# A change to a kernel

A Trainium2 kernel in Tile. Each change is traced through the code before it is run; then its result is given, and at the end why.

## The inputs

From the reference program:

~~~python
kernel_name = 'mk_sandwich_d1_jaxref_r4_2e9ffb'
_drawn_inputs = setup_inputs
def setup_inputs(seed: int=0):
    np.random.seed(seed)
    _w = jnp.asarray
    def _L0_attn_setup():
        import math
        import jax, jax.numpy as jnp
        import numpy as np
        N_HEADS = 16
        D_EMBED = 256
        key = jax.random.key(seed)
        ks = jax.random.split(key, 5)
        b, l, d = (2, 512, D_EMBED)
        return {'x': jax.random.normal(ks[0], (b, l, d), dtype=jnp.float32), 'w_in': jax.random.normal(ks[1], (3 * d, d), dtype=jnp.float32) * 0.02, 'b_in': jax.random.normal(ks[2], (3 * d,), dtype=jnp.float32) * 0.02, 'w_out': jax.random.normal(ks[3], (d, d), dtype=jnp.float32) * 0.02, 'b_out': jax.random.normal(ks[4], (d,), dtype=jnp.float32) * 0.02}
    _L0_attn_in = _L0_attn_setup()
    def _L0_ffn_setup():
        import jax, jax.numpy as jnp
        import numpy as np
        B, S, D, F, E, R = (4, 512, 256, 1024, 8, 4)
        key = jax.random.key(seed)
        ks = jax.random.split(key, 8)
        s_in = 1.0 / np.sqrt(D)
        s_ff = 1.0 / np.sqrt(F)
        return {'hidden_states': jax.random.normal(ks[0], (B, S, D), jnp.float32), 'gate_W': jax.random.normal(ks[1], (E, D), jnp.float32) * s_in, 'gate_b': jnp.zeros((E,), jnp.float32), 'wi_W': jax.random.normal(ks[2], (F, D), jnp.float32) * s_in, 'wi_b': jnp.zeros((F,), jnp.float32), 'wo_W': jax.random.normal(ks[3], (D, F), jnp.float32) * s_ff, 'wo_b': jnp.zeros((D,), jnp.float32), 'lora_A': jax.random.normal(ks[4], (E, R, D), jnp.float32) * s_in, 'lora_B': jax.random.normal(ks[5], (E, F, R), jnp.float32) * 0.02}
    _L0_ffn_in = _L0_ffn_setup()
    _d = {'L0_attn_x': _L0_attn_in['x'], 'L0_attn_w_in': _L0_attn_in['w_in'], 'L0_attn_b_in': _L0_attn_in['b_in'], 'L0_attn_w_out': _L0_attn_in['w_out'], 'L0_attn_b_out': _L0_attn_in['b_out'], 'L0_ffn_gate_W': _L0_ffn_in['gate_W'], 'L0_ffn_gate_b': _L0_ffn_in['gate_b'], 'L0_ffn_wi_W': _L0_ffn_in['wi_W'], 'L0_ffn_wi_b': _L0_ffn_in['wi_b'], 'L0_ffn_wo_W': _L0_ffn_in['wo_W'], 'L0_ffn_wo_b': _L0_ffn_in['wo_b'], 'L0_ffn_lora_A': _L0_ffn_in['lora_A'], 'L0_ffn_lora_B': _L0_ffn_in['lora_B']}
    _x0 = _d['L0_attn_x']
    _d['L0_attn_x'] = jax.random.normal(jax.random.fold_in(jax.random.key(seed), 1), (8, 512, 256), dtype=_x0.dtype)
    del _x0
    return _d
def setup_inputs(seed=0):
    import zlib
    import numpy as np
    out = dict(_drawn_inputs(seed))
    spreads = {'L0_ffn_gate_b': (0.0, 0.1), 'L0_ffn_wi_b': (0.0, 0.1), 'L0_ffn_wo_b': (0.0, 0.1)}
    factors = {}
    for name, (base, spread) in spreads.items():
        noise = np.random.default_rng([zlib.crc32(name.encode()), seed]).standard_normal(out[name].shape)
        drawn = base * np.exp(spread * noise) if base else spread * noise
        out[name] = jnp.asarray(drawn.astype(out[name].dtype))
    for name, factor in factors.items():
        out[name] = (out[name] * factor).astype(out[name].dtype)
    return out
~~~

## The kernel

This version passes the check below.

~~~python
from contextlib import ExitStack
import numpy as np
import concourse.bass as bass
import concourse.tile as tile
from concourse import mybir
from concourse._compat import with_exitstack
from concourse.masks import make_identity
F32 = mybir.dt.float32
F32R = mybir.dt.float32r
AF = mybir.ActivationFunctionType
ALU = mybir.AluOpType
AX = mybir.AxisListType
P = 128
H = 16
HD = 16
NE = 8
R = 4
EPS = 1e-5
SCALE = 0.25
@with_exitstack
def kernel_body(
    ctx: ExitStack,
    tc: tile.TileContext,
    x: bass.AP,
    wqk: bass.AP,
    bqk: bass.AP,
    wv: bass.AP,
    bv: bass.AP,
    wout: bass.AP,
    bout: bass.AP,
    wga: bass.AP,
    gb: bass.AP,
    wi: bass.AP,
    lb: bass.AP,
    low: bass.AP,
    wo: bass.AP,
    wob: bass.AP,
    out: bass.AP,
):
    nc = tc.nc
    B, L, D = x.shape
    NC = L // P
    ND = D // P
    F = wi.shape[2]
    NF = F // P
    NG = 2
    NP = 4
    GA = NE + NE * R
    KL = lb.shape[0]
    ER = NE * R
    const = ctx.enter_context(tc.tile_pool(name="const", bufs=1))
    io = ctx.enter_context(tc.tile_pool(name="io", bufs=3))
    work = ctx.enter_context(tc.tile_pool(name="work", bufs=2))
    small = ctx.enter_context(tc.tile_pool(name="small", bufs=2))
    ps_s = ctx.enter_context(tc.tile_pool(name="ps_s", bufs=3, space=bass.MemoryType.PSUM))
    ps_w = ctx.enter_context(tc.tile_pool(name="ps_w", bufs=2, space=bass.MemoryType.PSUM))
    def f32(t):
        return t.bitcast(F32)
    xts = {}
    def load_x(b):
        xts[b] = io.tile([P, NC, D], F32, tag="xt", name=f"xt_{b}")
        nc.sync.dma_start(out=xts[b], in_=x[b].rearrange("(p c) d -> p c d", c=NC))
    def split(hi, lo, src, eng):
        if eng is nc.gpsimd:
            eng.tensor_scalar(hi, src, 1.0, 0.0, ALU.mult, ALU.add)
        else:
            eng.tensor_copy(hi, src)
        eng.tensor_tensor(lo, src, f32(hi), ALU.subtract)
    def flat(t):
        n = len(t.shape) - 1
        if n == 1:
            return t
        names = "abcdef"[:n]
        return t.rearrange(f"p {' '.join(names)} -> p ({' '.join(names)})")
    def weight(name, src, eng, scale=None):
        hi = const.tile(list(src.shape), F32R, tag=f"{name}h", name=f"{name}h")
        lo = const.tile(list(src.shape), F32R, tag=f"{name}l", name=f"{name}l")
        fs, fh, fl = flat(src), flat(hi), flat(lo)
        n = fs.shape[1]
        for i in range(0, n, 1024):
            m = min(1024, n - i)
            t = work.tile([P, 1024], F32, tag="tok", name=f"{name}_{i}")
            nc.sync.dma_start(out=t[:, :m], in_=fs[:, i : i + m])
            split(fh[:, i : i + m], fl[:, i : i + m], t[:, :m], eng)
        return hi, lo
    def on_all_partitions(name, src):
        t = const.tile([P, src.shape[0]], F32, tag=name, name=name)
        nc.sync.dma_start(out=t, in_=src.partition_broadcast(P))
        return t
    load_x(0)
    wqk_h = const.tile([P, ND, 2, NG, P], F32R, tag="wqkh", name="wqkh")
    wqk_l = const.tile([P, ND, 2, NG, P], F32R, tag="wqkl", name="wqkl")
    wqk_f = work.tile([P, ND, 2, NG, P], F32, tag="tok", name="wqk_f")
    for dc in range(ND):
        nc.sync.dma_start(out=wqk_f[:, dc], in_=wqk[:, dc])
    bqk_sb = const.tile([P, 2, NG], F32, tag="bqk", name="bqk")
    nc.sync.dma_start(out=bqk_sb, in_=bqk)
    for dc in range(ND):
        q_f, k_f = flat(wqk_f[:, dc, 0]), flat(wqk_f[:, dc, 1])
        nc.vector.tensor_scalar(q_f, q_f, SCALE, None, ALU.mult)
        split(flat(wqk_h[:, dc]), flat(wqk_l[:, dc]), flat(wqk_f[:, dc]), nc.vector)
    nc.vector.tensor_scalar(bqk_sb[:, 0], bqk_sb[:, 0], SCALE, None, ALU.mult)
    ident = const.tile([P, P], F32, tag="ident", name="ident")
    make_identity(nc, ident)
    mhalf = const.tile([P, NC], F32, tag="mhalf", name="mhalf")
    nc.gpsimd.memset(mhalf, -0.5)
    rank = const.tile([P, NE], F32, tag="rank", name="rank")
    for e in range(NE):
        nc.gpsimd.memset(rank[:, e : e + 1], float(NE - e))
    wv_h, wv_l = weight("wv", wv, nc.gpsimd)
    bv_sb = on_all_partitions("bv", bv)
    load_x(1)
    late = {}
    def late_weights():
        late["wout"] = weight("wout", wout, nc.gpsimd)
        late["bout"] = on_all_partitions("bout", bout)
        yield
        t = work.tile([P, ND, GA], F32, tag="tok", name="wga_f")
        nc.sync.dma_start(out=t, in_=wga)
        wga_hl = const.tile([P, ND, 2, GA], F32R, tag="wga", name="wga")
        nc.vector.tensor_copy(wga_hl[:, :, 0], t)
        nc.vector.tensor_tensor(wga_hl[:, :, 1], t, f32(wga_hl[:, :, 0]), ALU.subtract)
        late["wga"] = wga_hl
        late["gb"] = on_all_partitions("gb", gb)
        yield
        t = work.tile([P, F], F32, tag="tok", name="lb_f")
        nc.sync.dma_start(out=t[:KL], in_=lb)
        low_sb = const.tile([P, 1], F32, tag="low", name="low")
        nc.sync.dma_start(out=low_sb[:KL], in_=low)
        lbs = const.tile([P, F], F32R, tag="lbs", name="lbs")
        hi = work.tile([P, F], F32R, tag="ln", name="lb_h")
        nc.vector.tensor_copy(hi[:KL], t[:KL])
        nc.vector.scalar_tensor_tensor(
            lbs[:KL], f32(hi[:KL]), low_sb[:KL], t[:KL], ALU.mult, ALU.add
        )
        late["lbs"] = lbs
        yield
        late["wi"] = weight("wi", wi, nc.gpsimd)
        yield
        late["wo"] = weight("wo", wo, nc.gpsimd)
        late["wob"] = on_all_partitions("wob", wob)
        yield
    axs_sb = []
    for i in range(2):
        t = const.tile([P, L], F32R, tag=f"axs{i}", name=f"axs{i}")
        nc.vector.memset(f32(t[3 * ER : 4 * ER]), 1.0)
        axs_sb.append(t)
    def split_ps(hi, lo, ps, how, bias=None, relu=False):
        n = ps.shape[1]
        func = AF.Relu if relu else AF.Identity
        kw = {} if bias is None else {"bias": bias}
        if how == "A":
            nc.scalar.activation(hi, ps, func, **kw)
            if relu:
                nc.vector.scalar_tensor_tensor(lo, ps, 0.0, f32(hi), ALU.max, ALU.subtract)
            elif bias is None:
                nc.vector.tensor_tensor(lo, ps, f32(hi), ALU.subtract)
            else:
                nc.vector.scalar_tensor_tensor(lo, ps, bias, f32(hi), ALU.add, ALU.subtract)
        else:
            full = work.tile([P, L], F32, tag="full", name="full", bufs=3)
            nc.scalar.activation(full[:, :n], ps, func, **kw)
            nc.gpsimd.tensor_scalar(hi, full[:, :n], 1.0, 0.0, ALU.mult, ALU.add)
            nc.gpsimd.tensor_tensor(lo, full[:, :n], f32(hi), ALU.subtract)
    def layernorm(src, cs, name, tag="ln"):
        n = len(cs)
        st = small.tile([P, NC, nc.vector.BN_STATS_DIM], F32, tag="st", name=f"st_{name}")
        mv = small.tile([P, NC, nc.vector.BN_AGGR_DIM], F32, tag="mv", name=f"mv_{name}")
        for i, c in enumerate(cs):
            nc.vector.bn_stats(st[:, i, :], src[:, c, :])
            nc.vector.bn_aggr(mv[:, i, :], st[:, i, :])
        yield
        nr = small.tile([P, 2, NC], F32, tag="nr", name=f"nr_{name}")
        nc.gpsimd.tensor_scalar(nr[:, 1, :n], mv[:, :n, 1], 1.0, EPS, ALU.mult, ALU.add)
        nc.gpsimd.tensor_tensor(nr[:, 1, :n], nr[:, 1, :n], mhalf[:, :n], ALU.pow)
        nc.gpsimd.tensor_scalar(nr[:, 0, :n], mv[:, :n, 0], -1.0, 0.0, ALU.mult, ALU.add)
        dst = work.tile([P, NC, D], F32, tag=tag, name=f"ln_{name}")
        for i, c in enumerate(cs):
            nc.gpsimd.tensor_scalar(
                dst[:, c, :], src[:, c, :], nr[:, 0, i : i + 1], nr[:, 1, i : i + 1],
                ALU.add, ALU.mult,
            )
        yield
        return dst
    def transposed(src, cs, dc, name):
        ps = ps_w.tile([P, L], F32, tag="ps", name=f"pst_{name}_{dc}")
        for i, c in enumerate(cs):
            nc.tensor.transpose(
                ps[:, i * P : (i + 1) * P], src[:, c, dc * P : (dc + 1) * P], ident
            )
        return ps[:, : len(cs) * P]
    def three(ps, wh, wl, xh, xl, start=True, stop=True):
        terms = [
            (w, xx)
            for k in range(len(wh))
            for w, xx in ((wh[k], xh[k]), (wh[k], xl[k]), (wl[k], xh[k]))
        ]
        for i, (w, xx) in enumerate(terms):
            nc.tensor.matmul(
                ps, w, xx, start=start and i == 0, stop=stop and i == len(terms) - 1
            )
    state = [{} for _ in range(B)]
    def project(b):
        st = state[b]
        allc = list(range(NC))
        xn = yield from layernorm(xts[b], allc, f"x_{b}")
        xh = work.tile([P, ND, L], F32R, tag="xnh", name=f"xnh_{b}", bufs=1)
        xl = work.tile([P, ND, L], F32R, tag="xnl", name=f"xnl_{b}", bufs=1)
        for dc in range(ND):
            ps = transposed(xn, allc, dc, f"xn_{b}")
            split_ps(xh[:, dc, :], xl[:, dc, :], ps, HOW["xn"])
            yield
        xhs = [xh[:, dc, :] for dc in range(ND)]
        xls = [xl[:, dc, :] for dc in range(ND)]
        for g in range(NG):
            for t in range(2):
                ps = ps_w.tile([P, L], F32, tag="ps", name=f"psqk_{b}_{g}_{t}")
                three(
                    ps,
                    [wqk_h[:, dc, t, g, :] for dc in range(ND)],
                    [wqk_l[:, dc, t, g, :] for dc in range(ND)],
                    xhs, xls,
                )
                hl = work.tile([P, 2, L], F32R, tag="hl", name=f"hl_{b}_{g}_{t}")
                split_ps(
                    hl[:, 0, :], hl[:, 1, :], ps, HOW["qk"], bias=bqk_sb[:, t, g : g + 1]
                )
                rows = work.tile([P, NP, L], F32R, tag="rows", name=f"rows_{b}_{g}_{t}", bufs=4)
                for i in range(2 * NP):
                    head = f32(hl[HD * i : HD * (i + 1)])
                    for u in range(2):
                        src = (head[:, u : u + 1, :].to_broadcast([HD, 2, L]), head)[t]
                        r0 = 64 * (i % 2) + 32 * u
                        nc.sync.dma_start(
                            out=f32(rows[r0 : r0 + 32, i // 2, :]), in_=src
                        )
                st["qk"[t], g] = rows
                yield
        v = work.tile([P, NC, D], F32, tag="v", name=f"v_{b}")
        for c2 in range(NC // 2):
            ps = ps_w.tile([P, 2, D], F32, tag="ps", name=f"psv_{b}_{c2}")
            for i in range(2):
                cols = slice((2 * c2 + i) * P, (2 * c2 + i + 1) * P)
                three(
                    ps[:, i, :],
                    [a[:, cols] for a in xhs], [a[:, cols] for a in xls],
                    [wv_h[:, dc, :] for dc in range(ND)], [wv_l[:, dc, :] for dc in range(ND)],
                )
                yield
            nc.vector.tensor_tensor(
                v[:, 2 * c2 : 2 * c2 + 2, :], ps,
                bv_sb.unsqueeze(1).to_broadcast([P, 2, D]), ALU.add,
            )
        st["v"] = v
    def scores(b, order):
        st = state[b]
        if "esum" not in st:
            st["esum"] = work.tile([P, NC, H], F32, tag="esum", name=f"esum_{b}")
        esum = st["esum"]
        for g, c in order:
            q, k = st["q", g], st["k", g]
            for j in range(NP):
                sc = ps_s.tile([P, 2, L], F32, tag="sc", name=f"sc_{b}_{g}_{c}_{j}")
                for e in range(2):
                    r0 = 64 * e
                    nc.tensor.matmul(
                        sc[:, e, :],
                        q[r0 : r0 + 64, j, c * P : (c + 1) * P],
                        k[r0 : r0 + 64, j, :],
                        start=True, stop=True,
                    )
                nmax = small.tile([P, 2], F32, tag="nmax", name=f"nmax_{b}_{g}_{c}_{j}", bufs=6)
                nc.vector.tensor_reduce(nmax, sc, AX.X, ALU.max, negate=True)
                for e in range(2):
                    h = 8 * g + 2 * j + e
                    nc.scalar.activation(
                        sc[:, e, :], sc[:, e, :], AF.Exp, bias=nmax[:, e : e + 1],
                        accum_out=esum[:, c, h : h + 1],
                    )
                yield
    def attend_and_feed(b, cs):
        st = state[b]
        n = len(cs)
        c0, c1 = cs[0], cs[-1] + 1
        name = f"{b}_{c0}"
        esum, v = st["esum"][:, c0:c1, :], st["v"][:, c0:c1, :]
        asum = small.tile([P, NC, H], F32, tag="asum", name=f"asum_{name}")[:, :n, :]
        nc.vector.reciprocal(asum, esum)
        nc.vector.tensor_mul(asum, esum, asum)
        o = work.tile([P, NC, D], F32, tag="tok", name=f"o_{name}")[:, :n, :]
        nc.gpsimd.tensor_tensor(
            o.rearrange("p c (h d) -> p (c h) d", d=HD),
            v.rearrange("p c (h d) -> p (c h) d", d=HD),
            asum.rearrange("p c h -> p (c h)").unsqueeze(2).to_broadcast([P, n * H, HD]),
            ALU.mult,
        )
        yield
        oh = work.tile([P, ND, L], F32R, tag="oh", name=f"oh_{name}", bufs=1)
        ol = work.tile([P, ND, L], F32R, tag="ol", name=f"ol_{name}", bufs=1)
        rel = list(range(n))
        for dc in range(ND):
            ps = transposed(o, rel, dc, f"o_{name}")
            split_ps(oh[:, dc, : n * P], ol[:, dc, : n * P], ps, HOW["o"])
            yield
        wout_h, wout_l = late["wout"]
        y = work.tile([P, NC, D], F32, tag="tok", name=f"y_{name}")
        for c2 in range(n // 2):
            ps = ps_w.tile([P, 2, D], F32, tag="ps", name=f"psy_{name}_{c2}")
            for i in range(2):
                cols = slice((2 * c2 + i) * P, (2 * c2 + i + 1) * P)
                three(
                    ps[:, i, :],
                    [oh[:, dc, cols] for dc in range(ND)],
                    [ol[:, dc, cols] for dc in range(ND)],
                    [wout_h[:, dc, :] for dc in range(ND)],
                    [wout_l[:, dc, :] for dc in range(ND)],
                )
                yield
            nc.vector.tensor_tensor(
                y[:, 2 * c2 : 2 * c2 + 2, :], ps,
                late["bout"].unsqueeze(1).to_broadcast([P, 2, D]), ALU.add,
            )
        yn = yield from layernorm(y, rel, f"y_{name}")
        x1 = work.tile([P, NC, D], F32, tag="x1", name=f"x1_{name}")
        nc.gpsimd.tensor_tensor(x1[:, :n], xts[b][:, c0:c1], yn[:, :n], ALU.add)
        yield
        x2 = yield from layernorm(x1, rel, f"x1_{name}")
        xh = work.tile([P, ND, L], F32R, tag="x2h", name=f"x2h_{name}", bufs=1)
        xl = work.tile([P, ND, L], F32R, tag="x2l", name=f"x2l_{name}", bufs=1)
        for dc in range(ND):
            ps = transposed(x2, rel, dc, f"x2_{name}")
            split_ps(xh[:, dc, : n * P], xl[:, dc, : n * P], ps, HOW["x2"])
            yield
        wga_hl = late["wga"]
        psg = ps_w.tile([P, NC, 2, GA], F32, tag="ps", name=f"psg_{name}")
        for c in range(n):
            cols = slice(c * P, (c + 1) * P)
            for dc in range(ND):
                nc.tensor.matmul(
                    psg[:, c], xh[:, dc, cols], wga_hl[:, dc], start=(dc == 0), stop=False
                )
                nc.tensor.matmul(
                    psg[:, c, 0], xl[:, dc, cols], wga_hl[:, dc, 0],
                    start=False, stop=(dc == ND - 1),
                )
        yield
        ga = small.tile([P, NC, GA], F32, tag="ga", name=f"ga_{name}")[:, :n]
        nc.vector.tensor_reduce(ga, psg[:, :n].rearrange("p c t m -> p c m t"), AX.X, ALU.add)
        lg = small.tile([P, NC, NE], F32, tag="lg", name=f"lg_{name}")[:, :n]
        nc.vector.tensor_add(
            lg, ga[:, :, :NE], late["gb"].unsqueeze(1).to_broadcast([P, n, NE])
        )
        best = small.tile([P, NC], F32, tag="best", name=f"best_{name}")[:, :n]
        nc.vector.tensor_reduce(best, lg, AX.X, ALU.max)
        nc.vector.tensor_tensor(
            lg, lg, best.unsqueeze(2).to_broadcast([P, n, NE]), ALU.is_equal
        )
        nc.vector.tensor_mul(lg, lg, rank.unsqueeze(1).to_broadcast([P, n, NE]))
        first = small.tile([P, NC], F32, tag="first", name=f"first_{name}")[:, :n]
        nc.vector.tensor_reduce(first, lg, AX.X, ALU.max)
        nc.vector.tensor_tensor(
            lg, lg, first.unsqueeze(2).to_broadcast([P, n, NE]), ALU.is_equal
        )
        ax = small.tile([P, NC, ER], F32, tag="ax", name=f"ax_{name}")[:, :n]
        nc.vector.tensor_tensor(
            ax.rearrange("p c (e r) -> p c e r", r=R),
            ga[:, :, NE:].rearrange("p c (e r) -> p c e r", r=R),
            lg.unsqueeze(3).to_broadcast([P, n, NE, R]),
            ALU.mult,
        )
        ax3 = small.tile([P, NC, 3, ER], F32R, tag="ax3", name=f"ax3_{name}", bufs=2)[:, :n]
        nc.vector.tensor_copy(ax3[:, :, 0], ax)
        nc.vector.tensor_copy(ax3[:, :, 1], ax)
        nc.vector.tensor_tensor(ax3[:, :, 2], ax, f32(ax3[:, :, 0]), ALU.subtract)
        yield
        psa = ps_w.tile([P, L], F32, tag="ps", name=f"psa_{name}")
        for c in range(n):
            nc.tensor.transpose(
                psa[: 3 * ER, c * P : (c + 1) * P],
                f32(ax3[:, c]).rearrange("p t m -> p (t m)"), ident,
            )
        axs = axs_sb[b % 2]
        nc.scalar.activation(axs[: 3 * ER, : n * P], psa[: 3 * ER, : n * P], AF.Copy)
        yield
        (wi_h, wi_l), (wo_h, wo_l), lbs = late["wi"], late["wo"], late["lbs"]
        z = work.tile([P, NC, D], F32, tag="tok", name=f"z_{name}")
        for half in range(n // 2):
            toks = slice(half * 2 * P, (half + 1) * 2 * P)
            hh, hl = [], []
            for f2 in range(NF // 2):
                ps = ps_w.tile([P, 2, 2 * P], F32, tag="ps", name=f"psh_{name}_{half}_{f2}")
                for i in range(2):
                    fs = slice((2 * f2 + i) * P, (2 * f2 + i + 1) * P)
                    three(
                        ps[:, i, :],
                        [wi_h[:, dc, fs] for dc in range(ND)],
                        [wi_l[:, dc, fs] for dc in range(ND)],
                        [xh[:, dc, toks] for dc in range(ND)],
                        [xl[:, dc, toks] for dc in range(ND)],
                        stop=False,
                    )
                    nc.tensor.matmul(
                        ps[:, i, :], lbs[:KL, fs], axs[:KL, toks], start=False, stop=True
                    )
                    yield
                a = work.tile([P, 2, 2 * P], F32R, tag="hTh", name=f"hTh_{name}_{half}_{f2}", bufs=5)
                c = work.tile([P, 2, 2 * P], F32R, tag="hTl", name=f"hTl_{name}_{half}_{f2}", bufs=5)
                split_ps(
                    a.rearrange("p i t -> p (i t)"), c.rearrange("p i t -> p (i t)"),
                    ps.rearrange("p i t -> p (i t)"), HOW["h"], relu=True,
                )
                for i in range(2):
                    hh.append(a[:, i])
                    hl.append(c[:, i])
            yield
            ps = ps_w.tile([P, 2, D], F32, tag="ps", name=f"psz_{name}_{half}")
            for i in range(2):
                cols = slice(i * P, (i + 1) * P)
                for f0 in range(0, NF, 2):
                    three(
                        ps[:, i, :],
                        [hh[f][:, cols] for f in range(f0, f0 + 2)],
                        [hl[f][:, cols] for f in range(f0, f0 + 2)],
                        [wo_h[:, f, :] for f in range(f0, f0 + 2)],
                        [wo_l[:, f, :] for f in range(f0, f0 + 2)],
                        start=(f0 == 0), stop=(f0 == NF - 2),
                    )
                    yield
            nc.vector.tensor_tensor(
                z[:, 2 * half : 2 * half + 2, :], ps,
                late["wob"].unsqueeze(1).to_broadcast([P, 2, D]), ALU.add,
            )
        zn = yield from layernorm(z, rel, f"z_{name}")
        res = work.tile([P, NC, D], F32, tag="res", name=f"res_{name}", bufs=1)
        nc.gpsimd.tensor_tensor(res[:, :n], x1[:, :n], zn[:, :n], ALU.add)
        nc.sync.dma_start(
            out=out[b].rearrange("(p c) d -> p c d", c=NC)[:, c0:c1], in_=res[:, :n]
        )
        yield
    for _ in project(0):
        pass
    def beside(b):
        if b + 2 < B:
            load_x(b + 2)
        if b == 0:
            yield from late_weights()
        if b + 1 < B:
            yield from project(b + 1)
        if b > 0:
            yield from attend_and_feed(b - 1, list(range(NC)))
    def run(steps, filler, ratio):
        owed = 0.0
        for _ in steps:
            owed += ratio
            while owed >= 1:
                owed -= 1
                next(filler, None)
    for b in range(B):
        filler = beside(b)
        if b < B - 1:
            run(scores(b, [(g, c) for g in range(NG) for c in range(NC)]), filler, RATIO)
        else:
            run(scores(b, [(g, c) for g in range(NG) for c in range(2)]), filler, 2 * RATIO)
            for _ in filler:
                pass
            filler = attend_and_feed(b, [0, 1])
            run(scores(b, [(g, c) for g in range(NG) for c in range(2, 4)]), filler, RATIO)
        for _ in filler:
            pass
    for _ in attend_and_feed(B - 1, [2, 3]):
        pass
HOW = {"xn": "A", "qk": "B", "o": "B", "x2": "A", "h": "B"}
RATIO = 2.0
def _k_major(w):
    n, k = w.shape
    return w.T.reshape(k // P, P, n).transpose(1, 0, 2)
def _laid_out(L0_attn_x, L0_attn_w_in, L0_attn_b_in, L0_attn_w_out, L0_attn_b_out,
              L0_ffn_gate_W, L0_ffn_gate_b, L0_ffn_wi_W, L0_ffn_wi_b, L0_ffn_wo_W, L0_ffn_wo_b,
              L0_ffn_lora_A, L0_ffn_lora_B):
    D = L0_attn_x.shape[-1]
    F = L0_ffn_wi_W.shape[0]
    w_in = L0_attn_w_in.reshape(H, 3, HD, D)
    b_in = L0_attn_b_in.reshape(H, 3, HD)
    wqk = w_in[:, :2].swapaxes(0, 1)
    bqk = b_in[:, :2].swapaxes(0, 1).reshape(2, 2, P)
    lb = L0_ffn_lora_B.transpose(0, 2, 1).reshape(-1, F)
    low = np.zeros((3 * NE * R + 2, 1), np.float32)
    low[NE * R : 2 * NE * R] = -1
    low[-1] = -1
    return {
        "x": L0_attn_x,
        "wqk": _k_major(wqk.reshape(-1, D)).reshape(P, D // P, 2, 2, P),
        "bqk": bqk.transpose(2, 0, 1),
        "wv": _k_major(w_in[:, 2].reshape(-1, D)),
        "bv": b_in[:, 2].reshape(-1),
        "wout": _k_major(L0_attn_w_out),
        "bout": L0_attn_b_out,
        "wga": _k_major(np.concatenate([L0_ffn_gate_W, L0_ffn_lora_A.reshape(-1, D)])),
        "gb": L0_ffn_gate_b,
        "wi": _k_major(L0_ffn_wi_W),
        "lb": np.concatenate([lb, lb, lb, L0_ffn_wi_b[None], L0_ffn_wi_b[None]]),
        "low": low,
        "wo": _k_major(L0_ffn_wo_W),
        "wob": L0_ffn_wo_b,
    }
def kernel(**inputs):
    import concourse.bacc as bacc
    from concourse.bass_utils import run_bass_kernel_spmd
    nc = bacc.Bacc("TRN2", target_bir_lowering=False, num_devices=1)
    arrays, args = {}, []
    for name, a in _laid_out(**{k: np.asarray(v) for k, v in inputs.items()}).items():
        a = np.ascontiguousarray(a)
        arrays[f"in_{name}"] = a
        args.append(
            nc.dram_tensor(
                f"in_{name}", a.shape, mybir.dt.from_np(a.dtype), kind="ExternalInput"
            ).ap()
        )
    args.append(
        nc.dram_tensor("out", arrays["in_x"].shape, F32, kind="ExternalOutput").ap()
    )
    with tile.TileContext(nc) as tc:
        kernel_body(tc, *args)
    return run_bass_kernel_spmd(nc, [arrays], core_ids=[0]).results[0]["out"]
~~~

## The check

Each version is built for the chip and then run in the instruction-level simulator with its race detector on. The run must end, and the outputs must be finite and agree with the reference within bounds. A version can fail by a data race, a semaphore race, a deadlock, NaN or inf, wrong values, a read of memory that it has not written, or a refusal by the build. The simulator fills memory that was never written with NaN and refuses most reads of bytes that still belong to an earlier tile. Tile gives a tile its slot at its first write; tiles of one tag take their slots in the order in which the code first writes them, while other ready work may be reordered; a deadlock over slots is found when the kernel is built.

## Change 1, to the kernel above

~~~diff
--- before.py
+++ after.py
@@ -51,6 +51,7 @@
     const = ctx.enter_context(tc.tile_pool(name="const", bufs=1))
     io = ctx.enter_context(tc.tile_pool(name="io", bufs=3))
     work = ctx.enter_context(tc.tile_pool(name="work", bufs=2))
+    unit = ctx.enter_context(tc.tile_pool(name="unit", bufs=2))
     small = ctx.enter_context(tc.tile_pool(name="small", bufs=2))
     ps_s = ctx.enter_context(tc.tile_pool(name="ps_s", bufs=3, space=bass.MemoryType.PSUM))
     ps_w = ctx.enter_context(tc.tile_pool(name="ps_w", bufs=2, space=bass.MemoryType.PSUM))
@@ -79,7 +80,7 @@
         n = fs.shape[1]
         for i in range(0, n, 1024):
             m = min(1024, n - i)
-            t = work.tile([P, 1024], F32, tag="tok", name=f"{name}_{i}")
+            t = work.tile([P, 1024], F32, tag="xn", name=f"{name}_{i}")
             nc.sync.dma_start(out=t[:, :m], in_=fs[:, i : i + m])
             split(fh[:, i : i + m], fl[:, i : i + m], t[:, :m], eng)
         return hi, lo
@@ -90,7 +91,7 @@
     load_x(0)
     wqk_h = const.tile([P, ND, 2, NG, P], F32R, tag="wqkh", name="wqkh")
     wqk_l = const.tile([P, ND, 2, NG, P], F32R, tag="wqkl", name="wqkl")
-    wqk_f = work.tile([P, ND, 2, NG, P], F32, tag="tok", name="wqk_f")
+    wqk_f = work.tile([P, ND, 2, NG, P], F32, tag="xn", name="wqk_f")
     for dc in range(ND):
         nc.sync.dma_start(out=wqk_f[:, dc], in_=wqk[:, dc])
     bqk_sb = const.tile([P, 2, NG], F32, tag="bqk", name="bqk")
@@ -115,7 +116,7 @@
         late["wout"] = weight("wout", wout, nc.gpsimd)
         late["bout"] = on_all_partitions("bout", bout)
         yield
-        t = work.tile([P, ND, GA], F32, tag="tok", name="wga_f")
+        t = work.tile([P, ND, GA], F32, tag="xn", name="wga_f")
         nc.sync.dma_start(out=t, in_=wga)
         wga_hl = const.tile([P, ND, 2, GA], F32R, tag="wga", name="wga")
         nc.vector.tensor_copy(wga_hl[:, :, 0], t)
@@ -123,12 +124,12 @@
         late["wga"] = wga_hl
         late["gb"] = on_all_partitions("gb", gb)
         yield
-        t = work.tile([P, F], F32, tag="tok", name="lb_f")
+        t = work.tile([P, F], F32, tag="xn", name="lb_f")
         nc.sync.dma_start(out=t[:KL], in_=lb)
         low_sb = const.tile([P, 1], F32, tag="low", name="low")
         nc.sync.dma_start(out=low_sb[:KL], in_=low)
         lbs = const.tile([P, F], F32R, tag="lbs", name="lbs")
-        hi = work.tile([P, F], F32R, tag="ln", name="lb_h")
+        hi = work.tile([P, F], F32R, tag="xn", name="lb_h")
         nc.vector.tensor_copy(hi[:KL], t[:KL])
         nc.vector.scalar_tensor_tensor(
             lbs[:KL], f32(hi[:KL]), low_sb[:KL], t[:KL], ALU.mult, ALU.add
@@ -142,11 +143,10 @@
         yield
     axs_sb = []
     for i in range(2):
-        t = const.tile([P, L], F32R, tag=f"axs{i}", name=f"axs{i}")
+        t = const.tile([P, 2 * P], F32R, tag=f"axs{i}", name=f"axs{i}")
         nc.vector.memset(f32(t[3 * ER : 4 * ER]), 1.0)
         axs_sb.append(t)
     def split_ps(hi, lo, ps, how, bias=None, relu=False):
-        n = ps.shape[1]
         func = AF.Relu if relu else AF.Identity
         kw = {} if bias is None else {"bias": bias}
         if how == "A":
@@ -158,37 +158,37 @@
             else:
                 nc.vector.scalar_tensor_tensor(lo, ps, bias, f32(hi), ALU.add, ALU.subtract)
         else:
-            full = work.tile([P, L], F32, tag="full", name="full", bufs=3)
-            nc.scalar.activation(full[:, :n], ps, func, **kw)
-            nc.gpsimd.tensor_scalar(hi, full[:, :n], 1.0, 0.0, ALU.mult, ALU.add)
-            nc.gpsimd.tensor_tensor(lo, full[:, :n], f32(hi), ALU.subtract)
-    def layernorm(src, cs, name, tag="ln"):
-        n = len(cs)
+            full = work.tile(list(ps.shape), F32, tag="full", name="full", bufs=3)
+            nc.scalar.activation(full, ps, func, **kw)
+            nc.gpsimd.tensor_scalar(hi, full, 1.0, 0.0, ALU.mult, ALU.add)
+            nc.gpsimd.tensor_tensor(lo, full, f32(hi), ALU.subtract)
+    def layernorm(src, n, pool, tag, name):
         st = small.tile([P, NC, nc.vector.BN_STATS_DIM], F32, tag="st", name=f"st_{name}")
         mv = small.tile([P, NC, nc.vector.BN_AGGR_DIM], F32, tag="mv", name=f"mv_{name}")
-        for i, c in enumerate(cs):
-            nc.vector.bn_stats(st[:, i, :], src[:, c, :])
-            nc.vector.bn_aggr(mv[:, i, :], st[:, i, :])
+        for c in range(n):
+            nc.vector.bn_stats(st[:, c, :], src[:, c, :])
+            nc.vector.bn_aggr(mv[:, c, :], st[:, c, :])
         yield
         nr = small.tile([P, 2, NC], F32, tag="nr", name=f"nr_{name}")
         nc.gpsimd.tensor_scalar(nr[:, 1, :n], mv[:, :n, 1], 1.0, EPS, ALU.mult, ALU.add)
         nc.gpsimd.tensor_tensor(nr[:, 1, :n], nr[:, 1, :n], mhalf[:, :n], ALU.pow)
         nc.gpsimd.tensor_scalar(nr[:, 0, :n], mv[:, :n, 0], -1.0, 0.0, ALU.mult, ALU.add)
-        dst = work.tile([P, NC, D], F32, tag=tag, name=f"ln_{name}")
-        for i, c in enumerate(cs):
+        dst = pool.tile([P, n, D], F32, tag=tag, name=f"ln_{name}")
+        for c in range(n):
             nc.gpsimd.tensor_scalar(
-                dst[:, c, :], src[:, c, :], nr[:, 0, i : i + 1], nr[:, 1, i : i + 1],
+                dst[:, c, :], src[:, c, :], nr[:, 0, c : c + 1], nr[:, 1, c : c + 1],
                 ALU.add, ALU.mult,
             )
         yield
         return dst
-    def transposed(src, cs, dc, name):
-        ps = ps_w.tile([P, L], F32, tag="ps", name=f"pst_{name}_{dc}")
-        for i, c in enumerate(cs):
-            nc.tensor.transpose(
-                ps[:, i * P : (i + 1) * P], src[:, c, dc * P : (dc + 1) * P], ident
-            )
-        return ps[:, : len(cs) * P]
+    def transposed(src, name):
+        ps = ps_w.tile([P, ND, 2 * P], F32, tag="ps", name=f"pst_{name}")
+        for dc in range(ND):
+            for c in range(2):
+                nc.tensor.transpose(
+                    ps[:, dc, c * P : (c + 1) * P], src[:, c, dc * P : (dc + 1) * P], ident
+                )
+        return ps
     def three(ps, wh, wl, xh, xl, start=True, stop=True):
         terms = [
             (w, xx)
@@ -202,13 +202,13 @@
     state = [{} for _ in range(B)]
     def project(b):
         st = state[b]
-        allc = list(range(NC))
-        xn = yield from layernorm(xts[b], allc, f"x_{b}")
+        xn = yield from layernorm(xts[b], NC, work, "xn", f"x_{b}")
         xh = work.tile([P, ND, L], F32R, tag="xnh", name=f"xnh_{b}", bufs=1)
         xl = work.tile([P, ND, L], F32R, tag="xnl", name=f"xnl_{b}", bufs=1)
-        for dc in range(ND):
-            ps = transposed(xn, allc, dc, f"xn_{b}")
-            split_ps(xh[:, dc, :], xl[:, dc, :], ps, HOW["xn"])
+        for h in range(2):
+            ps = transposed(xn[:, 2 * h : 2 * h + 2], f"xn_{b}_{h}")
+            toks = slice(h * 2 * P, (h + 1) * 2 * P)
+            split_ps(xh[:, :, toks], xl[:, :, toks], ps, HOW["xn"])
             yield
         xhs = [xh[:, dc, :] for dc in range(ND)]
         xls = [xl[:, dc, :] for dc in range(ND)]
@@ -278,62 +278,55 @@
                         accum_out=esum[:, c, h : h + 1],
                     )
                 yield
-    def attend_and_feed(b, cs):
+    def attend_and_feed(b, half):
         st = state[b]
-        n = len(cs)
-        c0, c1 = cs[0], cs[-1] + 1
-        name = f"{b}_{c0}"
-        esum, v = st["esum"][:, c0:c1, :], st["v"][:, c0:c1, :]
-        asum = small.tile([P, NC, H], F32, tag="asum", name=f"asum_{name}")[:, :n, :]
+        name = f"{b}_{half}"
+        cs = slice(2 * half, 2 * half + 2)
+        esum, v = st["esum"][:, cs, :], st["v"][:, cs, :]
+        asum = small.tile([P, 2, H], F32, tag="asum", name=f"asum_{name}")
         nc.vector.reciprocal(asum, esum)
         nc.vector.tensor_mul(asum, esum, asum)
-        o = work.tile([P, NC, D], F32, tag="tok", name=f"o_{name}")[:, :n, :]
+        o = unit.tile([P, 2, D], F32, tag="o", name=f"o_{name}")
         nc.gpsimd.tensor_tensor(
             o.rearrange("p c (h d) -> p (c h) d", d=HD),
             v.rearrange("p c (h d) -> p (c h) d", d=HD),
-            asum.rearrange("p c h -> p (c h)").unsqueeze(2).to_broadcast([P, n * H, HD]),
+            asum.rearrange("p c h -> p (c h)").unsqueeze(2).to_broadcast([P, 2 * H, HD]),
             ALU.mult,
         )
         yield
-        oh = work.tile([P, ND, L], F32R, tag="oh", name=f"oh_{name}", bufs=1)
-        ol = work.tile([P, ND, L], F32R, tag="ol", name=f"ol_{name}", bufs=1)
-        rel = list(range(n))
-        for dc in range(ND):
-            ps = transposed(o, rel, dc, f"o_{name}")
-            split_ps(oh[:, dc, : n * P], ol[:, dc, : n * P], ps, HOW["o"])
+        ps = transposed(o, f"o_{name}")
+        oh = unit.tile([P, ND, 2 * P], F32R, tag="oh", name=f"oh_{name}")
+        ol = unit.tile([P, ND, 2 * P], F32R, tag="ol", name=f"ol_{name}")
+        split_ps(flat(oh), flat(ol), flat(ps), HOW["o"])
+        yield
+        wout_h, wout_l = late["wout"]
+        y = unit.tile([P, 2, D], F32, tag="y", name=f"y_{name}")
+        ps = ps_w.tile([P, 2, D], F32, tag="ps", name=f"psy_{name}")
+        for i in range(2):
+            cols = slice(i * P, (i + 1) * P)
+            three(
+                ps[:, i, :],
+                [oh[:, dc, cols] for dc in range(ND)],
+                [ol[:, dc, cols] for dc in range(ND)],
+                [wout_h[:, dc, :] for dc in range(ND)],
+                [wout_l[:, dc, :] for dc in range(ND)],
+            )
             yield
-        wout_h, wout_l = late["wout"]
-        y = work.tile([P, NC, D], F32, tag="tok", name=f"y_{name}")
-        for c2 in range(n // 2):
-            ps = ps_w.tile([P, 2, D], F32, tag="ps", name=f"psy_{name}_{c2}")
-            for i in range(2):
-                cols = slice((2 * c2 + i) * P, (2 * c2 + i + 1) * P)
-                three(
-                    ps[:, i, :],
-                    [oh[:, dc, cols] for dc in range(ND)],
-                    [ol[:, dc, cols] for dc in range(ND)],
-                    [wout_h[:, dc, :] for dc in range(ND)],
-                    [wout_l[:, dc, :] for dc in range(ND)],
-                )
-                yield
-            nc.vector.tensor_tensor(
-                y[:, 2 * c2 : 2 * c2 + 2, :], ps,
-                late["bout"].unsqueeze(1).to_broadcast([P, 2, D]), ALU.add,
-            )
-        yn = yield from layernorm(y, rel, f"y_{name}")
-        x1 = work.tile([P, NC, D], F32, tag="x1", name=f"x1_{name}")
-        nc.gpsimd.tensor_tensor(x1[:, :n], xts[b][:, c0:c1], yn[:, :n], ALU.add)
-        yield
-        x2 = yield from layernorm(x1, rel, f"x1_{name}")
-        xh = work.tile([P, ND, L], F32R, tag="x2h", name=f"x2h_{name}", bufs=1)
-        xl = work.tile([P, ND, L], F32R, tag="x2l", name=f"x2l_{name}", bufs=1)
-        for dc in range(ND):
-            ps = transposed(x2, rel, dc, f"x2_{name}")
-            split_ps(xh[:, dc, : n * P], xl[:, dc, : n * P], ps, HOW["x2"])
-            yield
+        nc.vector.tensor_tensor(
+            y, ps, late["bout"].unsqueeze(1).to_broadcast([P, 2, D]), ALU.add
+        )
+        x1 = yield from layernorm(y, 2, unit, "x1", f"y_{name}")
+        nc.gpsimd.tensor_tensor(x1, xts[b][:, cs], x1, ALU.add)
+        yield
+        x2 = yield from layernorm(x1, 2, unit, "x2", f"x1_{name}")
+        ps = transposed(x2, f"x2_{name}")
+        xh = unit.tile([P, ND, 2 * P], F32R, tag="x2h", name=f"x2h_{name}")
+        xl = unit.tile([P, ND, 2 * P], F32R, tag="x2l", name=f"x2l_{name}")
+        split_ps(flat(xh), flat(xl), flat(ps), HOW["x2"])
+        yield
         wga_hl = late["wga"]
-        psg = ps_w.tile([P, NC, 2, GA], F32, tag="ps", name=f"psg_{name}")
-        for c in range(n):
+        psg = ps_w.tile([P, 2, 2, GA], F32, tag="ps", name=f"psg_{name}")
+        for c in range(2):
             cols = slice(c * P, (c + 1) * P)
             for dc in range(ND):
                 nc.tensor.matmul(
@@ -344,133 +337,140 @@
                     start=False, stop=(dc == ND - 1),
                 )
         yield
-        ga = small.tile([P, NC, GA], F32, tag="ga", name=f"ga_{name}")[:, :n]
-        nc.vector.tensor_reduce(ga, psg[:, :n].rearrange("p c t m -> p c m t"), AX.X, ALU.add)
-        lg = small.tile([P, NC, NE], F32, tag="lg", name=f"lg_{name}")[:, :n]
+        ga = small.tile([P, 2, GA], F32, tag="ga", name=f"ga_{name}")
+        nc.vector.tensor_reduce(ga, psg.rearrange("p c t m -> p c m t"), AX.X, ALU.add)
+        lg = small.tile([P, 2, NE], F32, tag="lg", name=f"lg_{name}")
         nc.vector.tensor_add(
-            lg, ga[:, :, :NE], late["gb"].unsqueeze(1).to_broadcast([P, n, NE])
-        )
-        best = small.tile([P, NC], F32, tag="best", name=f"best_{name}")[:, :n]
+            lg, ga[:, :, :NE], late["gb"].unsqueeze(1).to_broadcast([P, 2, NE])
+        )
+        best = small.tile([P, 2], F32, tag="best", name=f"best_{name}")
         nc.vector.tensor_reduce(best, lg, AX.X, ALU.max)
         nc.vector.tensor_tensor(
-            lg, lg, best.unsqueeze(2).to_broadcast([P, n, NE]), ALU.is_equal
-        )
-        nc.vector.tensor_mul(lg, lg, rank.unsqueeze(1).to_broadcast([P, n, NE]))
-        first = small.tile([P, NC], F32, tag="first", name=f"first_{name}")[:, :n]
+            lg, lg, best.unsqueeze(2).to_broadcast([P, 2, NE]), ALU.is_equal
+        )
+        nc.vector.tensor_mul(lg, lg, rank.unsqueeze(1).to_broadcast([P, 2, NE]))
+        first = small.tile([P, 2], F32, tag="first", name=f"first_{name}")
         nc.vector.tensor_reduce(first, lg, AX.X, ALU.max)
         nc.vector.tensor_tensor(
-            lg, lg, first.unsqueeze(2).to_broadcast([P, n, NE]), ALU.is_equal
-        )
-        ax = small.tile([P, NC, ER], F32, tag="ax", name=f"ax_{name}")[:, :n]
+            lg, lg, first.unsqueeze(2).to_broadcast([P, 2, NE]), ALU.is_equal
+        )
+        ax = small.tile([P, 2, ER], F32, tag="ax", name=f"ax_{name}")
         nc.vector.tensor_tensor(
             ax.rearrange("p c (e r) -> p c e r", r=R),
             ga[:, :, NE:].rearrange("p c (e r) -> p c e r", r=R),
-            lg.unsqueeze(3).to_broadcast([P, n, NE, R]),
+            lg.unsqueeze(3).to_broadcast([P, 2, NE, R]),
             ALU.mult,
         )
-        ax3 = small.tile([P, NC, 3, ER], F32R, tag="ax3", name=f"ax3_{name}", bufs=2)[:, :n]
+        ax3 = small.tile([P, 2, 3, ER], F32R, tag="ax3", name=f"ax3_{name}")
         nc.vector.tensor_copy(ax3[:, :, 0], ax)
         nc.vector.tensor_copy(ax3[:, :, 1], ax)
         nc.vector.tensor_tensor(ax3[:, :, 2], ax, f32(ax3[:, :, 0]), ALU.subtract)
         yield
-        psa = ps_w.tile([P, L], F32, tag="ps", name=f"psa_{name}")
-        for c in range(n):
+        psa = ps_w.tile([P, 2 * P], F32, tag="ps", name=f"psa_{name}")
+        for c in range(2):
             nc.tensor.transpose(
                 psa[: 3 * ER, c * P : (c + 1) * P],
                 f32(ax3[:, c]).rearrange("p t m -> p (t m)"), ident,
             )
-        axs = axs_sb[b % 2]
-        nc.scalar.activation(axs[: 3 * ER, : n * P], psa[: 3 * ER, : n * P], AF.Copy)
+        axs = axs_sb[half]
+        nc.scalar.activation(axs[: 3 * ER], psa[: 3 * ER], AF.Copy)
         yield
         (wi_h, wi_l), (wo_h, wo_l), lbs = late["wi"], late["wo"], late["lbs"]
-        z = work.tile([P, NC, D], F32, tag="tok", name=f"z_{name}")
-        for half in range(n // 2):
-            toks = slice(half * 2 * P, (half + 1) * 2 * P)
-            hh, hl = [], []
-            for f2 in range(NF // 2):
-                ps = ps_w.tile([P, 2, 2 * P], F32, tag="ps", name=f"psh_{name}_{half}_{f2}")
-                for i in range(2):
-                    fs = slice((2 * f2 + i) * P, (2 * f2 + i + 1) * P)
-                    three(
-                        ps[:, i, :],
-                        [wi_h[:, dc, fs] for dc in range(ND)],
-                        [wi_l[:, dc, fs] for dc in range(ND)],
-                        [xh[:, dc, toks] for dc in range(ND)],
-                        [xl[:, dc, toks] for dc in range(ND)],
-                        stop=False,
-                    )
-                    nc.tensor.matmul(
-                        ps[:, i, :], lbs[:KL, fs], axs[:KL, toks], start=False, stop=True
-                    )
-                    yield
-                a = work.tile([P, 2, 2 * P], F32R, tag="hTh", name=f"hTh_{name}_{half}_{f2}", bufs=5)
-                c = work.tile([P, 2, 2 * P], F32R, tag="hTl", name=f"hTl_{name}_{half}_{f2}", bufs=5)
-                split_ps(
-                    a.rearrange("p i t -> p (i t)"), c.rearrange("p i t -> p (i t)"),
-                    ps.rearrange("p i t -> p (i t)"), HOW["h"], relu=True,
-                )
-                for i in range(2):
-                    hh.append(a[:, i])
-                    hl.append(c[:, i])
-            yield
-            ps = ps_w.tile([P, 2, D], F32, tag="ps", name=f"psz_{name}_{half}")
+        hh, hl = [], []
+        for f2 in range(NF // 2):
+            ps = ps_w.tile([P, 2, 2 * P], F32, tag="ps", name=f"psh_{name}_{f2}")
             for i in range(2):
-                cols = slice(i * P, (i + 1) * P)
-                for f0 in range(0, NF, 2):
-                    three(
-                        ps[:, i, :],
-                        [hh[f][:, cols] for f in range(f0, f0 + 2)],
-                        [hl[f][:, cols] for f in range(f0, f0 + 2)],
-                        [wo_h[:, f, :] for f in range(f0, f0 + 2)],
-                        [wo_l[:, f, :] for f in range(f0, f0 + 2)],
-                        start=(f0 == 0), stop=(f0 == NF - 2),
-                    )
-                    yield
-            nc.vector.tensor_tensor(
-                z[:, 2 * half : 2 * half + 2, :], ps,
-                late["wob"].unsqueeze(1).to_broadcast([P, 2, D]), ALU.add,
-            )
-        zn = yield from layernorm(z, rel, f"z_{name}")
-        res = work.tile([P, NC, D], F32, tag="res", name=f"res_{name}", bufs=1)
-        nc.gpsimd.tensor_tensor(res[:, :n], x1[:, :n], zn[:, :n], ALU.add)
+                fs = slice((2 * f2 + i) * P, (2 * f2 + i + 1) * P)
+                three(
+                    ps[:, i, :],
+                    [wi_h[:, dc, fs] for dc in range(ND)],
+                    [wi_l[:, dc, fs] for dc in range(ND)],
+                    [xh[:, dc, :] for dc in range(ND)],
+                    [xl[:, dc, :] for dc in range(ND)],
+                    stop=False,
+                )
+                nc.tensor.matmul(ps[:, i, :], lbs[:KL, fs], axs[:KL], start=False, stop=True)
+                yield
+            a = work.tile([P, 2, 2 * P], F32R, tag="hTh", name=f"hTh_{name}_{f2}", bufs=5)
+            c = work.tile([P, 2, 2 * P], F32R, tag="hTl", name=f"hTl_{name}_{f2}", bufs=5)
+            split_ps(flat(a), flat(c), flat(ps), HOW["h"][f2], relu=True)
+            for i in range(2):
+                hh.append(a[:, i])
+                hl.append(c[:, i])
+        yield
+        z = unit.tile([P, 2, D], F32, tag="z", name=f"z_{name}")
+        ps = ps_w.tile([P, 2, D], F32, tag="ps", name=f"psz_{name}")
+        for i in range(2):
+            cols = slice(i * P, (i + 1) * P)
+            for f0 in range(0, NF, 2):
+                three(
+                    ps[:, i, :],
+                    [hh[f][:, cols] for f in range(f0, f0 + 2)],
+                    [hl[f][:, cols] for f in range(f0, f0 + 2)],
+                    [wo_h[:, f, :] for f in range(f0, f0 + 2)],
+                    [wo_l[:, f, :] for f in range(f0, f0 + 2)],
+                    start=(f0 == 0), stop=(f0 == NF - 2),
+                )
+                yield
+        nc.vector.tensor_tensor(
+            z, ps, late["wob"].unsqueeze(1).to_broadcast([P, 2, D]), ALU.add
+        )
+        res = yield from layernorm(z, 2, unit, "res", f"z_{name}")
+        nc.gpsimd.tensor_tensor(res, x1, res, ALU.add)
         nc.sync.dma_start(
-            out=out[b].rearrange("(p c) d -> p c d", c=NC)[:, c0:c1], in_=res[:, :n]
-        )
-        yield
+            out=out[b].rearrange("(p c) d -> p c d", c=NC)[:, cs], in_=res
+        )
+        yield
+    per = NG * NC * NP
+    streams = []
+    def stream(steps, n, t0, t1):
+        streams.append([steps, n, t0, t1, 0])
+    def advance(t):
+        for s in streams:
+            steps, n, t0, t1, done = s
+            while s[4] < n * min(1.0, (t - t0) / (t1 - t0)):
+                s[4] += 1
+                next(steps, None)
+    units = []
+    def unit_after(b, half):
+        steps = attend_and_feed(b, half)
+        units.append(steps)
+        if len(units) > 2:
+            for _ in units[-3]:
+                pass
+        yield from steps
     for _ in project(0):
         pass
-    def beside(b):
+    stream(late_weights(), 6, *[w for w in WIN["late"]])
+    for b in range(B):
+        t = per * b
+        if b + 1 < B:
+            stream(project(b + 1), 15, t + WIN["project"][0], t + WIN["project"][1])
+        last = b == B - 1
+        for half in range(2):
+            w0, w1 = WIN["last" if last else "attend"][half]
+            stream(unit_after(b, half), 34, t + w0, t + w1)
+    for b in range(B):
         if b + 2 < B:
             load_x(b + 2)
-        if b == 0:
-            yield from late_weights()
-        if b + 1 < B:
-            yield from project(b + 1)
-        if b > 0:
-            yield from attend_and_feed(b - 1, list(range(NC)))
-    def run(steps, filler, ratio):
-        owed = 0.0
-        for _ in steps:
-            owed += ratio
-            while owed >= 1:
-                owed -= 1
-                next(filler, None)
-    for b in range(B):
-        filler = beside(b)
         if b < B - 1:
-            run(scores(b, [(g, c) for g in range(NG) for c in range(NC)]), filler, RATIO)
+            order = [(g, c) for g in range(NG) for c in range(NC)]
         else:
-            run(scores(b, [(g, c) for g in range(NG) for c in range(2)]), filler, 2 * RATIO)
-            for _ in filler:
-                pass
-            filler = attend_and_feed(b, [0, 1])
-            run(scores(b, [(g, c) for g in range(NG) for c in range(2, 4)]), filler, RATIO)
-        for _ in filler:
+            order = [(g, c) for h in range(2) for g in range(NG) for c in range(2 * h, 2 * h + 2)]
+        for i, _ in enumerate(scores(b, order)):
+            advance(per * b + i + 1)
+    for i in range(2 * per):
+        advance(per * B + i)
+    for s in streams:
+        for _ in s[0]:
             pass
-    for _ in attend_and_feed(B - 1, [2, 3]):
-        pass
-HOW = {"xn": "A", "qk": "B", "o": "B", "x2": "A", "h": "B"}
-RATIO = 2.0
+WIN = {
+    "late": (0, 20),
+    "project": (1, 28),
+    "attend": ((32, 56), (40, 64)),
+    "last": ((16, 33), (32, 52)),
+}
+HOW = {"xn": "A", "qk": "B", "o": "B", "x2": "A", "h": "BBBB"}
 def _k_major(w):
     n, k = w.shape
     return w.T.reshape(k // P, P, n).transpose(1, 0, 2)
~~~

### Trace

1. Hunks in order.
 - New SBUF pool `unit`, bufs=2.
 - Staging tiles (`weight`, `wqk_f`, `wga_f`, `lb_f`, `lb_h`) move from tags `tok`/`ln` to `xn`.
 - `axs` shrinks to `[P, 2 * P]`.
 - `split_ps` takes the shape of `ps` for `full`.
 - `layernorm` takes `n`, a pool and a tag.
 - `transposed` packs both `dc` and two chunks into one bank.
 - `project` loops over halves.
 - `attend_and_feed(b, half)` handles two chunks, with tags o, oh, ol, y, x1, x2, x2h, x2l, z and res in `unit`; it normalises into `x1` and `res` and adds in place.
 - `HOW["h"]` becomes "BBBB".
 - The filler driver becomes `stream`/`advance`/`unit_after` with the windows in `WIN`.

2. Does SBUF still fit? Bytes per partition:
 - const: wqk 8192, small ones (bqk, ident, mhalf, rank) 576, wv 4096, bv 1024, wout 4096, bout 1024, wga+gb+low 676, lbs 4096, wi 16384, wo 16384, wob 1024, axs 2048. Sum 59620.
 - io: 12288.
 - work: xn 8192, xnh+xnl 8192, hl 8192, rows 32768, v 8192, esum 512, full 6144, hTh+hTl 20480. Sum 92672.
 - unit: 10 tags × 2 × 2048 = 40960.
 - small: about 3.7 KB.

 The total is about 209300. The Trainium skill puts usable space near 208 KiB, or 212992, so roughly 3.6 KB remains. The old layout had 2048 more in axs, 36864 in ln/x1/res/oh/ol/x2h/x2l, about 3072 more in small, and no 40960. That makes it about 1 KB larger, and it passed. Space closes.

3. PSUM: `sc` is 2 banks × 3 = 6, and `ps` is 1 × 2. The new `[P, ND, 2 * P]` is 2·256·4 = 2048 B, exactly one bank. `psg` is 640 B.

4. Layout and shapes.
 - `transposed(xn[:, 2h:2h+2])` writes `ps[:, dc, c*128:]`, and `split_ps(xh[:, :, toks], ...)` places it at column h·256 + c·128. This is chunk 2h+c at (2h+c)·128, as before. Operands are [128,2,256] on both sides; ACT and DVE read PSUM, with one PSUM input on DVE.
 - `flat(oh)`, `flat(ps)` and `flat(a)` are [128,512], and so is `full`. GpSimd touches only `full`, hi and lo in SBUF.
 - `cols` of `oh` and of `hh` run over 0..255.
 - `axs[:KL]` is 98 rows: 0..95 from the Copy, 96..97 from the memset of `t[96:128]`. Both `psa` chunks are written before the Copy.

5. Could a `start` clear a live group's bits? The Trainium skill says the first matmul clears the whole bank's bits in the quadrants it writes, not the data. In `psg`, c=0 gets its four matmuls before c=1 starts. In `psy`, `psh` and `psz`, i=0 ends before i=1 begins. The four transposes accumulate nothing. Each tile has its own bank, so no group is cut.

6. Is `esum` read before it is written in code order? `per` = 2·4·4 = 32. In `advance`, at t = t0 the target is 0, and before t0 it is negative.
 - For b < 7, `attend` starts at t > 32b+32, after all 32 score steps.
 - For b = 7 the order is half-first: steps 0..15 cover c=0,1 for both g. Window 16 first fires at t=241, after the 17th step, so columns 0:2 are complete for all 16 heads.
 - Half 1 starts above 256, after the last score.

 Every read has its writer ahead of it.

7. Are `q`, `k` and `v` ready for `scores(b+1)`? `project` yields 2+2+4+4 = 12, so 13 calls; n = 15 by t = 32b+28. `late_weights` yields 5; with n = 6 by t = 20 it is finished, and its first reader comes after 32. Names `wout`, `bout`, `wga`, `gb`, `lbs`, `wi`, `wo` and `wob` are all set.

8. `unit_after`: the yields are 13 before the feed-forward, 8+1, 8, 2, 1 = 33, so 34 calls exhaust it. Can draining `units[-3]` re-enter a running generator? `advance` runs one stream at a time, so the drained one is suspended; its outer `yield from` then simply ends. At t=241 the unit (7,0) drains (6,0), and at 257 (7,1) drains (6,1). So at most two units are open in code, matching bufs=2 of every `unit` tag.

9. Can `hTh` (5 slots, 4 held per unit until `psz`) deadlock? A unit takes them in calls 16, 18, 20, 22; the last reader is call 30.
 - Middle batches: 34/24 = 1.417 calls per step, second unit 8 steps later. Unit A reaches call 22 at t0+15 = 47; B's call 16 falls at 40+11 = 51. A's four come first, B's first takes the fifth, and B's second waits for A's `psz`. A's `psz` tile begins at call 23 (t=48), before B's first `psh` call 14 (t=50).
 - Tail: (6,1) reaches call 22 at t=247; (7,0), at 2 calls per step, reaches 16 at t=248. (6,1) opens `psz` at 248, ahead of (7,0) in stream order. The same order holds.

 No unit's needed tile sits behind another's waiting tile.

10. Could three streams lock two `ps` slots? Long holders are `psv`, `psy`, `psh`, `psg` and `psz`. The remaining matmuls of each use operands already produced from earlier tiles, never from a later `ps` tile, so as ready work they may pass a blocked first write. Evacuations need DVE, or ACT into `full`. `full` (3) may be held by two project tiles waiting on `hl`, then `rows`, whose slots free when `scores` leaves g=0 at step 16. Scores use only `ps_s`, `nmax` and `esum`, so that chain ends.

11. The `xn` tag (2 slots) in the late phase: late calls fall at t=1, 4, 7, 11, 14; project(1) calls 2, 3, 4 at t=3, 5, 7. The first-write order begins wout, ln_x_1, wga_f, lb_f, lb_h. Does `lb_h` wait on ln_x_1 for ever? It waits for the second-half transposes, written later in code at t=7, but those need only `ps` and xnh/xnl, none of which depend on `lbs` at that point. They proceed, and the slot frees.

12. Other reuse.
 - `xts[b+2]` takes the slot of b-1, whose last read is the `x1` add; nothing in that chain needs the load.
 - `v` and `esum`: half 1 of b-1 reads both by t = 32b+9; `v_{b+1}` is first written near t=20.
 - `mv` and `nr` may have three claimants, but `nr` follows in the same step as its `dst`.
 - `axs_sb[half]` is rewritten only after the earlier unit of the same half is fully emitted, so Tile sees the WAR dependency.
 - In-place `x1` and `res` adds run elementwise on GpSimd over the same partitions per core, and Tile orders them after `layernorm`.

13. Weighing: no fault was found. The riskiest access is unit (7,0)'s read of `esum` at t=241 while scores still run, closed by the half-first `order` with `"last": ((16, 33), ...)`. The slot question over `hTh` is closed by the windows together with the drain of `units[-3]`. The remaining doubt is scheduling over shared slots. The forecast is a pass.

Verdict before the run: it passes the check (chance of passing: 88 in 100).

### Result

The version passed the check.

## Why change 1 passed

A near version deadlocked:

~~~text
DeadlockException: Deadlock detected!
Tile ln_y_7_0_6672 (needed by I-6673, InstTensorScalarPtr from kernel.py::178) is waiting for a slot of tag 'x1' of pool 'unit' (bufs=2); all of that tag's slots are held by ln_y_6_0_6228, ln_y_6_1_6417.
If the tiles on a line above must be live at the same time, raise bufs= for their tag or give some of them another tag.
  line 514, in kernel: with tile.TileContext(nc) as tc:
~~~

From that version to this one:

~~~diff
--- before.py
+++ after.py
@@ -432,4 +432,12 @@
                 s[4] += 1
                 next(steps, None)
+    units = []
+    def unit_after(b, half):
+        steps = attend_and_feed(b, half)
+        units.append(steps)
+        if len(units) > 2:
+            for _ in units[-3]:
+                pass
+        yield from steps
     for _ in project(0):
         pass
@@ -442,5 +450,5 @@
         for half in range(2):
             w0, w1 = WIN["last" if last else "attend"][half]
-            stream(attend_and_feed(b, half), 34, t + w0, t + w1)
+            stream(unit_after(b, half), 34, t + w0, t + w1)
     for b in range(B):
         if b + 2 < B:
~~~

The easiest place to break was the hand-over from batch 6 to batch 7. Tag `x1` of pool `unit` has two slots. A unit's `ln_y` tile is held from its `layernorm` until `nc.gpsimd.tensor_tensor(res, x1, res, ALU.add)` in its 33rd call; the 34th only ends the generator.

Unit (6,0) runs from t=224 to 248, (6,1) from 232 to 256, and (7,0) starts calls at t=241 at two per step. Without `unit_after`, (7,0) reaches the `ln_y` write in its sixth call, at t=243. By then (6,0) has made 27 of its 34 calls and still holds its slot. The message names exactly these three tiles.

(6,0) was probably blocked in turn by the first-write order of a shared tag. For example, `st_x1_7_0` comes in code at t=244 and `st_z_6_0` at t=246. The message does not name that half of the cycle.

`for _ in units[-3]:` emits the rest of (6,0), 9 calls after its 25th, before (7,0) emits anything. So at most two units are open, which is the bound that `bufs=2` needs. The rule, that tiles of one tag are first written in code order, comes from the check; the slot count comes from the code and the message.

On a chip. No chip run of this version is shown, and a pass in the simulator leaves that open.

The trace in hindsight. The forecast was right. Step 8 decided it: the drain at t=241 leaves two open units, "matching bufs=2 of every `unit` tag".

One part of step 8 is false: "at 257 (7,1) drains (6,1)". At t=256 the target of (6,1) is already 34 of 34 calls, so that drain finds nothing left; only the one at 241 does work.

Step 9's "The same order holds" is false for the tail. (7,0) makes call 14, which opens its first `psh` tile, at t=247, one step before (6,1) opens `psz` at t=248. Only the order of the `hTh` tiles holds there: the fourth of (6,1) comes at 247 and the first of (7,0) at 248.

Step 13 calls the `esum` read the riskiest access and ties the drain to `hTh`; the near run shows `x1` as the place that fails.

Step 2's total rests on unprinted statistics widths, and steps 10 and 11 on ready work being reordered. The pass settles those doubts for the build and the simulator.

To carry over. When work units are interleaved by time windows and share slots of one tag, find where the windows overlap most and count how many units have written the tag without yet emitting its last read.
